# A change to a kernel

A Trainium2 kernel in raw Bass. Each change is traced through the code before it is run; then its result is given, and at the end why.

## The kernel

This version passes the check below. Parts that the changes do not touch are left out, as marked.

~~~python
import concourse.bass as bass
from concourse import mybir
from contextlib import ExitStack
class Chain:
    def __init__(self, engine, sem, base=0):
        self.engine, self.sem, self.base, self.n = engine, sem, base, 0
    def link(self, instruction):
        self.n += 1
        instruction.then_inc(self.sem, 1)
        self.engine.wait_ge(self.sem, self.base + self.n)
def reuse(engine, sem, n):
    if not (isinstance(n, int) and n == 0):
        engine.wait_ge(sem, n)
def at(k, each, offset):
    return k * each + offset
# ... lines 16 to 25 left out
def gnn_kernel(nc, x, src, dst, edge, W1, b1, g1, be1, W2, b2, g2, be2, W3, b3, eps1, out):
# ... lines 27 to 32 left out
    ds = bass.ds
    P = 128
    NODES, D = x.shape
    EDGES = edge.shape[0]
    EPS = 1e-5
    TG = 5
    EG = TG * P
    S = 5
    G = EDGES // EG
    SB = G // S
    WIN = 48
    NW = -(-NODES // WIN)
    HC = TG * D
    NP = 125
    NT = NODES // NP
    CT = 4
    CN = CT * NP
    PT = S * CT
    PIECES = NT // PT
    CHUNKS = NT // CT
    TABLE_POOL = 3 * NODES // 4
    BODY = 4 * S
    BODIES = G // BODY
# ... lines 56 to 61 left out
    x_v = x.rearrange("(p t) c -> p t c", p=NP)
# ... lines 63 to 65 left out
    counts_dram = nc.dram_tensor("counts_scratch", (NODES,), fp32, kind="Internal").ap()
    shares_dram = nc.dram_tensor("shares_scratch", (NODES,), fp32, kind="Internal").ap()
# ... lines 68 to 70 left out
    ctx = ExitStack()
    with ctx:
        def sb(where, name, shape, dt=fp32):
            return where.enter_context(nc.sbuf_tensor(name, shape, dt))
        in_use = []
        def sem(name):
            in_use.append(nc.alloc_semaphore(name))
            return in_use[-1]
        def sems(name):
            return [sem(f"{name}{s}") for s in range(S)]
# ... lines 81 to 84 left out
        steps = ctx.enter_context(nc.semaphore("steps"))
        def carry_wait(engine):
            engine.sem_inc(steps, 1)
        gathered_x = [ctx.enter_context(nc.semaphore(f"gathered_x{s}")) for s in range(2 * S)]
        gathered_x1 = [ctx.enter_context(nc.semaphore(f"gathered_x1{s}")) for s in range(2 * S)]
        gathered_general = ctx.enter_context(nc.semaphore("gathered_general"))
        table = sb(ctx, "table", [P, NODES + WIN])
        x_nodes = sb(ctx, "x_nodes", [NP, NT * D])
        src_idx = sb(ctx, "src_idx", [P, (SB + 1) * S * TG], int32)
        rel5 = sb(ctx, "rel5", [P, G, TG])
        base_all = sb(ctx, "base_all", [P, G])
        base_row = sb(ctx, "base_row", [1, SB, 8], int32)
        idx_ring = sb(ctx, "idx_ring", [P, S, TG], int32)
        ident = sb(ctx, "ident", [P, P])
        halves = sb(ctx, "halves", [P, P])
        window = sb(ctx, "window", [P, WIN])
        flag = sb(ctx, "flag", [1, 1], int32)
# ... lines 102 to 118 left out
        PS = ctx.enter_context(nc.psum_tensor("PS", [P, 8, 512], fp32))
        def banks(first, n, parts, cols):
            return PS[0:parts, first:first + n, :].rearrange("p b c -> p (b c)")[:, 0:cols]
        WORD = 4
        TABLE_AT = 16512
        table_bytes = table[0:D, 0:NODES].bitcast(mybir.dt.uint8)
        x3 = x_nodes[:, :].rearrange("p (t c) -> p t c", c=D)
        table_t = table[:, 0:NODES].rearrange("f (p t) -> f t p", t=NT)
        idx_flat = idx_ring[:, :, :].rearrange("p s j -> p (s j)")
        EVERY = S
        PERIODS = BODY // EVERY
        COPIED_SLOT = EVERY + 4
        BY_DVE, BY_ACT = 4, 3
        STEP = 32
# ... lines 133 to 140 stand in the diff
            return [dve.snap(reg, min_val=0, max_val=NODES - 1) for reg in pair_regs[two]]
# ... lines 142 to 164 left out
        s_x = sem("s_x")
# ... lines 166 to 169 left out
        with ExitStack() as here:
# ... lines 171 to 191 left out
                    def _(sp):
                        sp.dma_start(src_rows[:, :], src_v).then_inc(s_src, 16)
                        sp.dma_start(dst_rows[:, :], dst_v).then_inc(s_dst, 16)
                        sp.dma_start(base_in[:, :], first_v, allow_slow_non_contiguous=True).then_inc(s_first, 16)
                        sp.dma_start(x_nodes[:, :], x_v.rearrange("p t c -> p (t c)")).then_inc(s_x, 16)
                        sp.wait_ge(at_made, 2)
                        sp.dma_start(copied_at_dram, at_rows[:, :, :]).then_inc(copied_at_stored, 16)
# ... lines 199 to 225 left out
                    def _(pe):
                        pe.wait_ge(s_ident, 1)
                        for q in range(S):
                            pe.wait_ge(src_float, q + 1)
                            if q >= 2:
                                pe.wait_ge(pieces_taken, q - 1)
                            turn_indices(pe, q, q, index_tiles(src_rows), pieces_put)
# ... lines 233 to 254 left out
            Z = sb(here, "Z", [P, RING, TG, 2 * D])
# ... lines 256 to 260 left out
            off = sb(here, "off", [P, 1])
# ... lines 262 to 267 stand in the diff
            dst_taken = sem("dst_taken")
# ... lines 269 to 275 left out
            count_added = sem("count_added")
# ... lines 277 to 279 left out
            zt_taken = sem("zt_taken")
            dense_done = sem("dense_done")
# ... lines 282 to 291 left out
            with nc.Block() as block:
                @block.sync
                def _(sp):
                    def body(k, slots):
                        for s in range(slots):
                            if isinstance(k, int) and k == 0 and s == RING:
                                sp.wait_ge(copied_at_stored, 16)
                                for row in range(2):
                                    sp.dma_start(copied_at[row * PERIODS:(row + 1) * PERIODS, :, :],
                                                 copied_at_dram[1:, row, :].rearrange("(k t) p -> t k p", t=PERIODS)
                                                 ).then_inc(copied_at_loaded, 16)
# ... lines 303 to 309 stand in the diff
                        r = g % RING
                        if g >= RING:
# ... lines 312 to 322 stand in the diff
                    for q in range(S):
# ... lines 324 to 339 left out
                    def turn_rows(k, s):
# ... lines 341 to 351 stand in the diff
                        pe.wait_ge(zt_taken, at(k, BODY, s + 1))
                        if ab == 0:
# ... lines 354 to 357 left out
                        if alone:
                            nc.tensor.matmul(PS[D:P, bank, 0:HC], W1_sb[:, :], ZT[:, s % 2, HC:2 * HC],
# ... lines 360 to 377 stand in the diff
                    pe.wait_ge(var_in, 1)
# ... lines 379 to 381 left out
                def _(act):
# ... lines 383 to 386 left out
                    def body(k, slots):
                        for s in range(slots):
                            act.wait_ge(rows_done, at(k, BODY, s + 1))
                            wait_at(act, dense_done, k, BODY, s - 1)
# ... lines 391 to 396 stand in the diff
                    act.dma_start(h_dram[G - 1], h_ring[0:D, 2, :]).then_inc(h_stored[2], 16)
# ... lines 398 to 402 left out
                def _(dve):
# ... lines 404 to 435 left out
                    def one_hot(k, s):
                        wait_at(dve, dense_done, k, BODY, s + 1 - 10)
                        nc.vector.tensor_tensor(
                            hot[:, s // 2 % 5, s % 2, :, :], window[:, :].unsqueeze(1).to_broadcast([P, TG, WIN]),
                            rel5[:, ds(at(k, BODY, s), 1), :].rearrange("p g t -> p (g t)").unsqueeze(2)
# ... lines 441 to 448 stand in the diff
                        for c in range(2):
                            nc.vector.bn_stats(stats[:, ds(at(k, 120, 12 * q + 6 * c), 6)],
                                               PS[:, bank + c, 0:HC]).then_inc(stats_done, 1)
# ... lines 452 to 457 left out
                    def body(k, slots):
                        firsts = {}
                        for q in range(slots // 2):
                            for t in range(-(-2 * q // S), (2 * q + 1) // S + 1):
                                firsts[t] = load_pair_windows(dve, at(k, 4, t), t % 2)
                            one_hot(k, 2 * q + 2)
# ... lines 464 to 469 stand in the diff
                            dve.wait_ge(dense_done, G)
                            nc.vector.bn_stats(stats[:, 6 * (G - 1):6 * G], PS[:, bank, 0:HC]).then_inc(stats_done, 1)
                            count(k, 2 * q, firsts[0])
                            dve.wait_ge(h_stored[q % 5], 32 * k)
                            nc.vector.tensor_scalar(h_ring[0:D, q % 5, :].rearrange("p (c e) -> p c e", c=2),
                                                    PS[0:D, bank:bank + 2, 0:HC], b1c[0:D, :], None,
                                                    ALU.add).then_inc(h_ready, 1)
# ... lines 477 to 482 stand in the diff
                    dve.wait_ge(mean_put, 1)
# ... lines 484 to 496 left out
        def pass_b(here):
            hT = sb(here, "hT", [P, 5, EG])
            mT = sb(here, "mT", [P, 5, EG])
            msg = sb(here, "msg", [P, 5, TG, 2, D])
            hot = sb(here, "hot", [P, 5, 2, TG, WIN])
# ... lines 502 to 504 left out
            rows_dve = sem("rows_dve")
            rows_act = sem("rows_act")
# ... lines 507 to 518 stand in the diff
                        for q in range(slots // 2):
# ... lines 520 to 581 left out
                def _(dve):
# ... lines 583 to 601 left out
                    def body(k, slots):
# ... lines 603 to 610 left out
                        for q in range(slots // 2):
                            pair = (2 * (q - BEHIND), 2 * (q - BEHIND) + 1)
                            one_hot(k, q + 1, 1 if slots < BODY and q + 1 == slots // 2 else 2)
                            load_behind(pair)
# ... lines 615 to 642 stand in the diff
            silu_done = sem("gb_silu_done")
            turned = sem("gb_turned")
            msg_ready = sem("gb_msg_ready")
            hot_ready = sem("gb_hot_ready")
# ... lines 647 to 653 stand in the diff
                def _(sp):
                    with sp.If(sp.value_load(flag[0:1, 0:1], min_val=0, max_val=1) > 0):
                        with sp.Fori(0, G) as g:
                            sp.wait_ge(silu_done, g + 1)
                            sp.dma_start(h_slot[:, :], h_dram[g]).then_inc(h_in, 16)
                @block.scalar
                def _(act):
                    with act.If(act.value_load(flag[0:1, 0:1], min_val=0, max_val=1) > 0):
                        act.sem_inc(silu_done, 1)
                        with act.Fori(0, G) as g:
                            act.wait_ge(h_in, g * 16 + 16)
                            act.wait_ge(turned, g + 1)
                            act.activation(silu_slot[:, :], h_slot[:, :], ACT.Silu, bias=shift_col[0:D, :],
                                           scale=scale_col[0:D, :]).then_inc(silu_done, 1)
# ... lines 668 to 674 stand in the diff
                            pe.wait_ge(silu_done, g + 2)
# ... lines 676 to 682 left out
                            carry_wait(pe)
                            with pe.Fori(0, NW) as w:
# ... lines 685 to 704 stand in the diff
                            outside(dve, chain, cur, rel5[:, ds(g, 1), :].rearrange("p a t -> p (a t)"),
                                    base_all[:, ds(g, 1)], P)
                            carry_wait(dve)
                            with dve.Fori(0, NW) as w:
# ... lines 709 to 714 left out
                                dve.wait_ge(hot_ready, g * NW + w + 1)
                                nc.vector.tensor_scalar(cur[:, 0, :], cur[:, 0, :], -float(WIN), None,
# ... lines 717 to 724 stand in the diff
        def halves_of(put, i):
# ... lines 726 to 744 left out
        def shares_of(var, i):
            return var[:, i * PT:(i + 1) * PT].unsqueeze(2).to_broadcast(wide_z)
# ... lines 747 to 754 stand in the diff
            root = sb(here, "root_n", [D, 1])
            act_ring = sb(here, "act_ring", [D, S, CN])
# ... lines 757 to 773 stand in the diff
# ... lines 774 to 788 left out
# ... lines 789 to 809 stand in the diff
                        else:
                            sp.wait_ge(x1_by_dve, i + 1 - POOL_PIECES)
                        sp.dma_start(x1_v[:, i * PT * D:(i + 1) * PT * D],
                                     x_nodes[:, i * PT * D:(i + 1) * PT * D]).then_inc(x1_stored, 16)
# ... lines 814 to 825 stand in the diff
# ... lines 826 to 832 left out
                    for i in range(POOL_PIECES):
# ... lines 834 to 836 left out
                        nc.gpsimd.tensor_tensor(piece(i), piece(i), shares_of(var_z, i),
# ... lines 838 to 860 stand in the diff
                                pe.wait_ge(h2_ready, (i - 1) * S + s + 1)
                            nc.tensor.matmul(PS[0:D, s, 0:CN].rearrange("f (t p) -> f t p", t=CT),
                                             W2_sb[:, :], table_t[:, ds((i * S + s) * CT, CT), :],
                                             start=True, stop=True).then_inc(h2_put, 1)
# ... lines 865 to 868 left out
                    for i in range(PIECES):
                        if i >= 2:
                            pe.wait_ge(n_z_ready, i - 1)
                        for s in range(S):
                            pe.wait_ge(act_ready[s], i + 1)
                            for t in range(CT):
                                last = nc.tensor.transpose(halves_of(PS, i)[:, s * CT + t, :],
                                                           act_ring[:, s, t * NP:(t + 1) * NP], ident[0:D, 0:D])
# ... lines 877 to 892 stand in the diff
                            carry_wait(act)
                            act.activation(table_t[0:D, ds((i * S + s) * CT, CT), :],
                                           PS[0:D, s, 0:CN].rearrange("f (t p) -> f t p", t=CT),
                                           ACT.Identity, bias=b2c[:, :]).then_inc(h2_ready, 1)
# ... lines 897 to 919 left out
                    deviation(PIECES - 2, PIECES - 1)
# ... lines 921 to 931 stand in the diff
                        nc.vector.tensor_tensor(sums, sums, shares[D:P, n, :], ALU.mult).then_inc(means_done, 1)
                    def turn(i):
                        for s in range(S):
                            k = i * S + s
                            dve.wait_ge(h2_ready, k + 1)
                            nc.vector.bn_stats(stats[:, ds(k * 6, 6)], table_t[0:D, ds(k * CT, CT), :]
                                               ).then_inc(h2_stats, 1)
# ... lines 939 to 970 left out
        with ExitStack() as here:
# ... lines 972 to 975 left out
            SUMS = 4
# ... lines 977 to 980 left out
            dve_copied = sem("dve_copied")
            act_copied = sem("act_copied")
# ... lines 983 to 992 left out
            def by_engine(k, s):
# ... lines 994 to 1011 stand in the diff
                return table_t[0:D, c * CT:(c + 1) * CT, :].rearrange("f (u a) p -> f u a p", a=2)[:, :, odd, :]
            with nc.Block() as block:
                @block.sync
                def _(sp):
                    def load(k, s):
                        wait_at(sp, sum_put, k, BODY, s + 1 - RING)
                        sp.dma_start(E[:, s % RING, :, :], edge_v[at(k, BODY, s)]).then_inc(e_loaded[s % RING], 16)
                    def body(k, slots):
                        for s in range(slots):
                            load(k, s)
                    all_bodies(sp, body)
# ... lines 1023 to 1089 left out
                def _(act):
                    def body(k, slots):
                        for s in range(slots):
                            act.wait_ge(sum_put, at(k, BODY, s + 1))
                            wait_at(act, summed, k, BODY, s + 1 - RING)
# ... lines 1095 to 1103 stand in the diff
                    act.wait_ge(x1T_odd, CHUNKS)
                    act.wait_ge(x1T_even, CHUNKS)
# ... lines 1106 to 1108 left out
                def _(dve):
# ... lines 1110 to 1120 left out
                    def body(k, slots):
                        for s in range(slots):
                            if s % S == 0:
                                load_windows(dve, at(k, 4, s // S))
                                firsts = windows_of_turn(dve)
                            if not (slots < BODY and s + AHEAD >= slots):
# ... lines 1127 to 1135 stand in the diff
                    nc.vector.tensor_scalar(W3T[0:D, :], W3T[0:D, :], eps1c[0:D, :], None, ALU.mult)
# ... lines 1137 to 1160 left out
                def _(sp):
                    with sp.If(sp.value_load(flag[0:1, 0:1], min_val=0, max_val=1) > 0):
                        with sp.Fori(0, G) as g:
                            sp.wait_ge(msg_ready, g + 1)
                            sp.dma_start(E[:, :, :], edge_v[g]).then_inc(e_in, 16)
# ... lines 1166 to 1177 left out
                def _(act):
                    with act.If(act.value_load(flag[0:1, 0:1], min_val=0, max_val=1) > 0):
                        act.sem_inc(msg_ready, 1)
                        with act.Fori(0, G) as g:
                            act.wait_ge(sum_in, g + 1)
                            act.wait_ge(added, g * NW + 1)
                            act.activation(msg[:, :, :], E[:, :, :], ACT.Relu).then_inc(msg_ready, 1)
# ... lines 1185 to 1246 left out
                def _(sp):
                    for i in range(PIECES):
                        sp.wait_ge(y_ready, i + 1)
                        sp.dma_start(out_v[:, i * PT * D:(i + 1) * PT * D],
                                     x_nodes[:, i * PT * D:(i + 1) * PT * D]).then_inc(y_stored, 16)
                    sp.wait_ge(y_stored, 16 * PIECES)
                @block.tensor
                def _(pe):
                    for i in range(PIECES):
                        if i >= 2:
                            pe.wait_ge(biased, i - 1)
                        for t in range(PT):
                            last = nc.tensor.matmul(halves_of(PS, i)[:, t, :], table_t[:, i * PT + t, :], W3T[:, :],
                                                    start=True, stop=True)
                        last.then_inc(lin_put, 1)
# ... lines 1262 to 1321 left out
~~~

## The check

Each version is built for the chip and then run in the instruction-level simulator with its race detector on. The run must end, and the outputs must be finite and agree with the reference within bounds. A version can fail by a data race, a semaphore race, a deadlock, NaN or inf, wrong values, a read of memory that it has not written, or a refusal by the build. The simulator fills memory that was never written with NaN and refuses most reads of bytes that still belong to an earlier tile.

## Change 1, to the kernel above

~~~diff
--- before.py
+++ after.py
@@ -133,8 +133,33 @@
         copied_at = sb(ctx, "copied_at", [2 * PERIODS, BODIES, P], int32)
         copied_at_stored = ctx.enter_context(nc.semaphore("copied_at_stored"))
         copied_at_loaded = ctx.enter_context(nc.semaphore("copied_at_loaded"))
+        counts_out = ctx.enter_context(nc.semaphore("counts_out"))
+        shares_out = ctx.enter_context(nc.semaphore("shares_out"))
         copied_at_dram = nc.dram_tensor("copied_at_scratch", (SB, 2, P), int32, kind="Internal").ap()
         COPIED = [g for g in range(COPIED_SLOT, G, EVERY)]
+        def copy_rows(engine, kind, row, k, T, step, copy, to, copied):
+            row = PERIODS * row + T
+            _, columns = nc.values_load_multi_w_load_instructions(
+                copied_at[row:row + 1, ds(at(k, 1, 0), 1), step * STEP:(step + 1) * STEP].rearrange("o a n -> o (a n)"),
+                [kind], min_val=TABLE_AT, max_val=TABLE_AT + WORD * (NODES - 1),
+                skip_runtime_bounds_check_because="src holds numbers of nodes")
+            for n, column in enumerate(columns):
+                last = copy(to[:, T % 2, step * STEP + n:step * STEP + n + 1].bitcast(mybir.dt.uint8),
+                            table_bytes[:, ds(column - TABLE_AT, WORD)])
+            if step == P // STEP - 1:
+                last.then_inc(copied, 1)
+        def by_act(to, of):
+            return nc.scalar.activation(to, of, ACT.Copy)
+        def by_dve(to, of):
+            return nc.vector.tensor_copy(to, of)
+        def outside(dve, chain, cur, rel, base, parts):
+            one = cur[:, 1, :]
+            chain.link(nc.vector.tensor_scalar(cur[:, 0, :], rel, 0.0, None, ALU.is_lt))
+            chain.link(nc.vector.tensor_scalar(one, rel, float(WIN - 1), None, ALU.is_gt))
+            chain.link(nc.vector.tensor_tensor(cur[:, 0, :], cur[:, 0, :], one, ALU.add))
+            chain.link(nc.vector.tensor_scalar(one, rel, base, 1.0, ALU.add, ALU.add))
+            chain.link(nc.vector.tensor_tensor(cur[:, 0, :], cur[:, 0, :], one, ALU.mult))
+            chain.link(nc.vector.tensor_scalar(cur[:, 0, :], cur[:, 0, :], -1.0, None, ALU.add))
         window_regs = [nc.vector.alloc_register(f"window_reg{s}") for s in range(S)]
         pair_regs = [[nc.vector.alloc_register(f"window_reg_{two}_{s}") for s in range(S)] for two in range(2)]
         def pair_windows(dve, two):
@@ -262,6 +287,37 @@
             var = sb(here, "var", [P, 1])
             ones_bf = sb(here, "ones_bf", [P, D], bf16)
             hot = sb(here, "hot_a", [P, 5, 2, TG, WIN], bf16)
+            rows_dve = sb(here, "a_rows_by_dve", [D, 2, P])
+            rows_act = sb(here, "a_rows_by_act", [D, 2, P])
+            hot_out = sb(here, "hot_outside", [P, TG, WIN], bf16)
+            cur_out = sb(here, "cur_outside", [P, 2, TG])
+            A_COPIED_SLOT = BODY + 4
+            TURN_FROM = 2
+            dve_copied = sem("a_dve_copied")
+            act_copied = sem("a_act_copied")
+            x_put = sem("a_x_put")
+            x_ready = sem("a_x_ready")
+            sums_zeroed = sem("sums_zeroed")
+            counts_done = sem("counts_done")
+            ga_hot_ready = sem("ga_hot_ready")
+            ga_summed = sem("ga_summed")
+            ga_added = sem("ga_added")
+            ga_moved_on = sem("ga_moved_on")
+            ga_chain = sem("ga_chain")
+            def by_engine(k, s):
+                return s % EVERY == COPIED_SLOT % EVERY and not (isinstance(k, int) and k * BODY + s < A_COPIED_SLOT)
+            def copied_count(k, s):
+                return at(k, PERIODS, (s - COPIED_SLOT % EVERY) // EVERY - (PERIODS - 1))
+            def chunks_of(k, s):
+                if not (isinstance(k, int) and k == 0):
+                    return ()
+                return [c for c in (2 * (s - TURN_FROM), 2 * (s - TURN_FROM) + 1) if 0 <= c < CHUNKS]
+            def xT_put(c, odd):
+                return PS[odd * D:(odd + 1) * D, 1 + 2 * (c % 2), P:P + 2 * NP].rearrange("f (u p) -> f u p", p=NP)
+            def xT_rows(c, odd):
+                return table_t[0:D, c * CT:(c + 1) * CT, :].rearrange("f (u a) p -> f u a p", a=2)[:, :, odd, :]
+            def copies_in_turn(k, s):
+                return EVERY * (PERIODS - 1) <= s if isinstance(k, int) and k == 0 else k is not BODIES
             dst_float = sem("dst_float")
             first_float = sem("first_float")
             dst_put = sem("dst_put")
@@ -303,7 +359,9 @@
                             wait_at(sp, rows_done, k, BODY, s + 1 - RING)
                             sp.dma_start(Z[:, s % RING, :, D:2 * D], edge_v[at(k, BODY, s)]).then_inc(e_loaded[s % RING], 16)
                     all_bodies(sp, body)
-                    sp.wait_ge(s_x, 16)
+                    sp.wait_ge(counts_done, 1)
+                    sp.dma_start(counts_dram.rearrange("(o n) -> o n", o=1), table[D:D + 1, 0:NODES]).then_inc(counts_out, 16)
+                    sp.wait_ge(sums_zeroed, 1)
                 @block.gpsimd
                 def _(pool):
                     for g in range(G):
@@ -312,11 +370,15 @@
                             pool.wait_ge(rows_done, g + 1 - RING)
                             carry_wait(pool)
                         for j in range(TG):
+                            if g >= A_COPIED_SLOT and g in COPIED and j in (BY_DVE, BY_ACT):
+                                continue
                             n = g * TG + j
                             nc.gpsimd.indirect_dma_start(
                                 out=Z[:, r, j, 0:D], out_offset=None, in_=x,
                                 in_offset=bass.IndirectOffsetOnAxis(ap=src_idx[:, n:n + 1], axis=0)
                             ).then_inc(gathered[r], 16)
+                    pool.wait_ge(counts_out, 16)
+                    nc.gpsimd.memset(table[D:P, :], 0.0).then_inc(sums_zeroed, 1)
                 @block.tensor
                 def _(pe):
                     pe.wait_ge(dst_float, 1)
@@ -341,11 +403,38 @@
                         r = s % RING
                         wait_at(pe, zt_taken, k, BODY, s - 1)
                         pe.wait_ge(e_loaded[r], at(k, 32, 16 * (s // RING) + 16))
-                        pe.wait_ge(gathered[r], at(k, 32 * TG, 16 * TG * (s // RING) + 16 * TG))
+                        put = banks(2 * (s % 2), 2, P, EG)
+                        own = (BY_DVE, BY_ACT) if by_engine(k, s) else ()
+                        for j, copied, rows in ((BY_DVE, dve_copied, rows_dve), (BY_ACT, act_copied, rows_act)):
+                            if j in own:
+                                pe.wait_ge(copied, copied_count(k, s))
+                                nc.tensor.matmul(put[D:P, j * P:(j + 1) * P], Z[:, r, j, D:2 * D], ident[:, :],
+                                                 start=True, stop=True)
+                                nc.tensor.matmul(put[0:D, j * P:(j + 1) * P], ident[0:D, 0:D],
+                                                 rows[:, s // EVERY % 2 ^ 1, :], start=True, stop=True)
+                        pe.wait_ge(gathered[r], gathered_by(k, s))
                         for j in range(TG):
-                            last = nc.tensor.transpose(banks(2 * (s % 2), 2, P, EG)[:, j * P:(j + 1) * P],
-                                                       Z[:, r, j, :], ident[:, :])
+                            if j not in own:
+                                last = nc.tensor.transpose(put[:, j * P:(j + 1) * P], Z[:, r, j, :], ident[:, :])
                         last.then_inc(rows_done, 1)
+                    def gathered_by(k, s):
+                        if s % EVERY != COPIED_SLOT % EVERY:
+                            return at(k, 32 * TG, 16 * TG * (s // RING) + 16 * TG)
+                        if isinstance(k, int):
+                            g = k * BODY + s
+                            return sum(48 if c >= A_COPIED_SLOT else 16 * TG for c in range(g % RING, g + 1, RING))
+                        return at(k, 2 * 48, 48 * (s // RING + 1) + 2 * (16 * TG - 48))
+                    def turn_x(k, s):
+                        for c in chunks_of(k, s):
+                            if c >= 2:
+                                pe.wait_ge(x_ready, 2 * (c - 1))
+                            else:
+                                pe.wait_ge(s_x, 16)
+                            for u in range(2):
+                                last = nc.tensor.transpose(PS[:, 1 + 2 * (c % 2), P + u * NP:P + (u + 1) * NP],
+                                                           x_nodes[:, (4 * c + 2 * u) * D:(4 * c + 2 * u + 2) * D],
+                                                           ident[0:NP, 0:NP])
+                            last.then_inc(x_put, 1)
                     def dense(k, s, alone):
                         q, ab = s // 2, s % 2
                         bank = 4 + 2 * (q % 2)
@@ -360,18 +449,31 @@
                                              start=True, stop=True)
                         pe.wait_ge(hot_ready, at(k, BODY, s + 1))
                         for j in range(TG):
-                            last = nc.tensor.matmul(PS[0:D, bank + ab, HC:HC + WIN], ones_bf[:, :],
+                            last = nc.tensor.matmul(PS[D:P, bank + ab, HC:HC + WIN], ones_bf[:, :],
                                                     hot[:, q % 5, ab, j, :], start=(j == 0), stop=(j == TG - 1))
                         last.then_inc(dense_done, 1)
                     def body(k, slots):
                         for s in range(slots):
                             if not (slots < BODY and s == slots - 1):
                                 turn_rows(k, s + 1)
+                            turn_x(k, s)
                             dense(k, s, slots < BODY and s == slots - 1)
                     turn_rows(0, 0)
                     all_bodies(pe, body)
                     pe.wait_ge(count_added, G)
                     pe.wait_ge(h_ready, PAIRS + 1)
+                    with pe.If(pe.value_load(flag[0:1, 0:1], min_val=0, max_val=1) > 0):
+                        pe.sem_inc(ga_summed, 1)
+                        with pe.Fori(0, G) as g:
+                            pe.wait_ge(ga_moved_on, g * NW + 1)
+                            carry_wait(pe)
+                            with pe.Fori(0, NW) as w:
+                                pe.wait_ge(ga_hot_ready, g * NW + w + 1)
+                                pe.wait_ge(ga_added, g * NW + w + 1)
+                                for j in range(TG):
+                                    last = nc.tensor.matmul(PS[D:P, 1, 0:WIN], ones_bf[:, :], hot_out[:, j, :],
+                                                            start=(j == 0), stop=(j == TG - 1))
+                                last.then_inc(ga_summed, 1)
                     pe.wait_ge(mean_in, 1)
                     nc.tensor.matmul(PS[:, 6, 0:1], halves[:, :], moments[:, 0:1], start=True,
                                      stop=True).then_inc(mean_put, 1)
@@ -391,6 +493,16 @@
                             act.activation(ZT[:, s % 2, :], banks(2 * (s % 2), 2, P, EG), ACT.Copy).then_inc(zt_taken, 1)
                             if s % 2 == 1 and not (isinstance(k, int) and k == 0 and s == 1):
                                 store(k, s // 2 - 1)
+                            for c in chunks_of(k, s):
+                                act.wait_ge(x_put, c + 1)
+                                for odd in range(2):
+                                    act.activation(xT_rows(c, odd), xT_put(c, odd), ACT.Copy).then_inc(x_ready, 1)
+                            if slots == BODY and s % EVERY < P // STEP and copies_in_turn(k, s):
+                                if isinstance(k, int) and s == EVERY * (PERIODS - 1):
+                                    act.wait_ge(x_ready, 2 * CHUNKS)
+                                    act.wait_ge(copied_at_loaded, 32)
+                                copy_rows(act, mybir.EngineType.Activation, 1, k, s // EVERY, s % EVERY, by_act, rows_act,
+                                          act_copied)
                     all_bodies(act, body)
                     store(BODIES, 1)
                     act.wait_ge(h_ready, PAIRS + 1)
@@ -441,8 +553,19 @@
                             .to_broadcast([P, TG, WIN]), ALU.is_equal).then_inc(hot_ready, 1)
                     def count(k, s, firsts):
                         wait_at(dve, count_added, k, BODY, s)
-                        nc.vector.tensor_tensor(table[0:D, ds(firsts[s % S], WIN)], table[0:D, ds(firsts[s % S], WIN)],
-                                                PS[0:D, 4 + s % 4, HC:HC + WIN], ALU.add).then_inc(count_added, 1)
+                        nc.vector.tensor_tensor(table[D:P, ds(firsts[s % S], WIN)], table[D:P, ds(firsts[s % S], WIN)],
+                                                PS[D:P, 4 + s % 4, HC:HC + WIN], ALU.add).then_inc(count_added, 1)
+                    def copy_steps(k, q):
+                        steps = P // STEP * PERIODS
+                        for n in range(q * steps * 2 // BODY, (q + 1) * steps * 2 // BODY):
+                            T, step = n // (P // STEP), n % (P // STEP)
+                            if isinstance(k, int):
+                                if T < PERIODS - 1:
+                                    continue
+                                if step == 0:
+                                    dve.wait_ge(x_ready, 2 * CHUNKS)
+                                    dve.wait_ge(copied_at_loaded, 32)
+                            copy_rows(dve, mybir.EngineType.DVE, 0, k, T, step, by_dve, rows_dve, dve_copied)
                     def pair(k, q, firsts):
                         bank = 4 + 2 * (q % 2)
                         dve.wait_ge(dense_done, at(k, BODY, 2 * q + 2))
@@ -464,6 +587,8 @@
                             pair(k, q, firsts)
                             if 2 * q + 3 < slots or slots == BODY:
                                 one_hot(k, 2 * q + 3)
+                            if slots == BODY:
+                                copy_steps(k, q)
                         if slots < BODY:
                             q = slots // 2
                             bank = 4 + 2 * (q % 2)
@@ -477,6 +602,32 @@
                     one_hot(0, 0)
                     one_hot(0, 1)
                     all_bodies(dve, body)
+                    dve.wait_ge(count_added, G)
+                    with dve.If(dve.value_load(flag[0:1, 0:1], min_val=0, max_val=1) > 0):
+                        dve.sem_inc(ga_added, 1)
+                        dve.sem_inc(ga_moved_on, 1)
+                        with dve.Fori(0, G) as g:
+                            chain = Chain(dve, ga_chain, g * 6)
+                            dve.wait_ge(ga_moved_on, g * NW + 1)
+                            outside(dve, chain, cur_out, rel5[:, ds(g, 1), :].rearrange("p a t -> p (a t)"),
+                                    base_all[:, ds(g, 1)], P)
+                            carry_wait(dve)
+                            with dve.Fori(0, NW) as w:
+                                dve.wait_ge(ga_summed, g * NW + w + 1)
+                                dve.wait_ge(ga_moved_on, g * NW + w + 1)
+                                nc.vector.tensor_tensor(
+                                    hot_out[:, :, :], window[:, :].unsqueeze(1).to_broadcast([P, TG, WIN]),
+                                    cur_out[:, 0, :].unsqueeze(2).to_broadcast([P, TG, WIN]),
+                                    ALU.is_equal).then_inc(ga_hot_ready, 1)
+                                dve.wait_ge(ga_hot_ready, g * NW + w + 1)
+                                nc.vector.tensor_scalar(cur_out[:, 0, :], cur_out[:, 0, :], -float(WIN), None,
+                                                        ALU.add).then_inc(ga_moved_on, 1)
+                                dve.wait_ge(ga_summed, g * NW + w + 2)
+                                dve.wait_ge(ga_added, g * NW + w + 1)
+                                nc.vector.tensor_tensor(table[D:P, ds(w * WIN, WIN)], table[D:P, ds(w * WIN, WIN)],
+                                                        PS[D:P, 1, 0:WIN], ALU.add).then_inc(ga_added, 1)
+                        dve.wait_ge(ga_added, G * NW + 1)
+                    dve.sem_inc(counts_done, 1)
                     chain = Chain(dve, a_chain)
                     dve.wait_ge(stats_done, G)
                     nc.vector.bn_aggr(moments[:, :], stats[:, :]).then_inc(mean_in, 1)
@@ -507,12 +658,22 @@
             hot_ready = sem("hot_ready")
             summed = sem("summed")
             added = sem("added")
+            counts = sb(here, "counts", [NP, NT])
+            counts_in = sem("counts_in")
+            shares_made = sem("shares_made")
+            count_chain = sem("count_chain")
             DVE_TILES = 2
             BEHIND = 2
             def turned_rows(q, by_act):
                 bank, tiles = 2 * (q % 2) + by_act, TG - DVE_TILES if by_act else DVE_TILES
                 return PS[:, bank, 0:tiles * P].rearrange("p (j a c) -> p j a c", j=tiles, a=2)
             with nc.Block() as block:
+                @block.gpsimd
+                def _(pool):
+                    pool.dma_start(counts[:, :], counts_dram.rearrange("(p t) -> p t", p=NP)).then_inc(counts_in, 16)
+                    pool.wait_ge(shares_made, 1)
+                    pool.dma_start(shares_dram.rearrange("(p t) -> p t", p=NP), counts[:, :]).then_inc(shares_out, 16)
+                    pool.wait_ge(shares_out, 16)
                 @block.sync
                 def _(sp):
                     def body(k, slots):
@@ -615,28 +776,27 @@
                             add_behind(pair[0])
                             take(k, q, 2)
                             add_behind(pair[1])
+                            if isinstance(k, int) and k == 0 and q == 5:
+                                make_shares()
                         if slots < BODY:
                             last = range(2 * (slots // 2 - BEHIND), slots)
                             take(k, slots // 2, 1)
                             load_behind(last)
                             for s in last:
                                 add_behind(s)
+                    def make_shares():
+                        chain = Chain(dve, count_chain)
+                        dve.wait_ge(counts_in, 16)
+                        chain.link(nc.vector.tensor_scalar(counts[:, :], counts[:, :], 1.0, None, ALU.max))
+                        nc.vector.reciprocal(counts[:, :], counts[:, :]).then_inc(shares_made, 1)
                     one_hot(0, 0, 2)
                     all_bodies(dve, body)
         with ExitStack() as here:
             pass_b(here)
-        def outside(dve, chain, cur, rel, base, parts):
-            one = cur[:, 1, :]
-            chain.link(nc.vector.tensor_scalar(cur[:, 0, :], rel, 0.0, None, ALU.is_lt))
-            chain.link(nc.vector.tensor_scalar(one, rel, float(WIN - 1), None, ALU.is_gt))
-            chain.link(nc.vector.tensor_tensor(cur[:, 0, :], cur[:, 0, :], one, ALU.add))
-            chain.link(nc.vector.tensor_scalar(one, rel, base, 1.0, ALU.add, ALU.add))
-            chain.link(nc.vector.tensor_tensor(cur[:, 0, :], cur[:, 0, :], one, ALU.mult))
-            chain.link(nc.vector.tensor_scalar(cur[:, 0, :], cur[:, 0, :], -1.0, None, ALU.add))
         with ExitStack() as here:
             h_slot = sb(here, "h_slot", [D, EG])
             silu_slot = sb(here, "silu_slot", [D, EG])
-            msg = sb(here, "msg_g", [P, TG, 2 * D])
+            msg = sb(here, "msg_g", [P, TG, D])
             hot = sb(here, "hot_g", [P, TG, WIN])
             cur = sb(here, "cur_g", [P, 2, TG])
             h_in = sem("gb_h_in")
@@ -647,7 +807,6 @@
             summed = sem("gb_summed")
             added = sem("gb_added")
             moved_on = sem("gb_moved_on")
-            ones_set = sem("gb_ones_set")
             gb_chain = sem("gb_chain")
             with nc.Block() as block:
                 @block.sync
@@ -668,7 +827,6 @@
                 @block.tensor
                 def _(pe):
                     with pe.If(pe.value_load(flag[0:1, 0:1], min_val=0, max_val=1) > 0):
-                        pe.wait_ge(ones_set, 1)
                         pe.sem_inc(turned, 1)
                         pe.sem_inc(summed, 1)
                         with pe.Fori(0, G) as g:
@@ -685,20 +843,19 @@
                                 pe.wait_ge(hot_ready, g * NW + w + 1)
                                 pe.wait_ge(added, g * NW + w + 1)
                                 for j in range(TG):
-                                    last = nc.tensor.matmul(PS[:, 1, 0:WIN], msg[:, j, :], hot[:, j, :],
+                                    last = nc.tensor.matmul(PS[D:P, 1, 0:WIN], msg[:, j, :], hot[:, j, :],
                                                             start=(j == 0), stop=(j == TG - 1))
                                 last.then_inc(summed, 1)
                 @block.vector
                 def _(dve):
                     with dve.If(dve.value_load(flag[0:1, 0:1], min_val=0, max_val=1) > 0):
-                        nc.vector.memset(msg[:, :, 0:D], 1.0).then_inc(ones_set, 1)
                         dve.sem_inc(added, 1)
                         dve.sem_inc(moved_on, 1)
                         dve.sem_inc(msg_ready, 1)
                         with dve.Fori(0, G) as g:
                             chain = Chain(dve, gb_chain, g * 6)
                             dve.wait_ge(turned, g + 2)
-                            nc.vector.tensor_copy(msg[:, :, D:2 * D],
+                            nc.vector.tensor_copy(msg[:, :, :],
                                                   PS[:, 2, 0:HC].rearrange("p (t c) -> p t c", c=D)
                                                   ).then_inc(msg_ready, 1)
                             dve.wait_ge(moved_on, g * NW + 1)
@@ -717,8 +874,8 @@
                                                         ALU.add).then_inc(moved_on, 1)
                                 dve.wait_ge(summed, g * NW + w + 2)
                                 dve.wait_ge(added, g * NW + w + 1)
-                                nc.vector.tensor_tensor(table[:, ds(w * WIN, WIN)], table[:, ds(w * WIN, WIN)],
-                                                        PS[:, 1, 0:WIN], ALU.add).then_inc(added, 1)
+                                nc.vector.tensor_tensor(table[D:P, ds(w * WIN, WIN)], table[D:P, ds(w * WIN, WIN)],
+                                                        PS[D:P, 1, 0:WIN], ALU.add).then_inc(added, 1)
         wide_z = [NP, PT, D]
         def piece(i):
             return x3[:, i * PT:(i + 1) * PT, :]
@@ -747,8 +904,6 @@
         clear_semaphores()
         with ExitStack() as here:
             QUARTER = NODES // 4
-            x_ring = sb(here, "x_ring", [NP, S, CT, D])
-            counts = sb(here, "counts", [NP, NT])
             shares = sb(here, "shares", [P, 4, QUARTER])
             stats = sb(here, "stats_n", [D, CHUNKS * 6])
             moments = sb(here, "moments_n", [D, 2])
@@ -757,17 +912,9 @@
             square = sb(here, "square_n", [NP, 2, PT, D])
             mean_z = sb(here, "mean_z_n", [NP, PT])
             var_z = sb(here, "var_z_n", [NP, NT])
-            x_loaded = sems("x_loaded")
-            x_turned = sems("x_turned")
-            counts_out = sem("counts_out")
-            counts_in = sem("counts_in")
-            shares_made = sem("shares_made")
-            shares_out = sem("shares_out")
             shares_in = [sem(f"shares_in{n}") for n in range(4)]
             means_done = sem("means_done")
             last_mean_done = sem("last_mean_done")
-            count_chain = sem("count_chain")
-            xT_ready = sems("xT_ready")
             h2_put = sem("h2_put")
             h2_ready = sem("h2_ready")
             h2_stats = sem("h2_stats")
@@ -789,21 +936,9 @@
             x1_by_dve = sem("x1_by_dve")
             x1_stored = sem("x1_stored")
             POOL_PIECES = 2
-            def x_rows(i, s, odd):
-                return table_t[0:D, ds((i * S + s) * CT, CT), :].rearrange("f (u a) p -> f u a p", a=2)[:, :, odd, :]
-            def x_put(s, odd):
-                return PS[odd * D:(odd + 1) * D, s, 0:2 * NP].rearrange("f (u p) -> f u p", p=NP)
             with nc.Block() as block:
                 @block.sync
                 def _(sp):
-                    def turn(i):
-                        for s in range(S):
-                            reuse(sp, x_turned[s], i)
-                            sp.dma_start(x_ring[:, s, :, :], x_v[:, ds((i * S + s) * CT, CT), :]
-                                         ).then_inc(x_loaded[s], 16)
-                    turn(0)
-                    with sp.Fori(1, PIECES) as i:
-                        turn(i)
                     for i in range(PIECES):
                         if i < POOL_PIECES:
                             sp.wait_ge(x1_by_pool, i + 1)
@@ -814,12 +949,6 @@
                     sp.wait_ge(x1_stored, 16 * PIECES)
                 @block.gpsimd
                 def _(pool):
-                    pool.dma_start(counts_dram.rearrange("(o n) -> o n", o=1), table[0:1, 0:NODES]).then_inc(counts_out, 16)
-                    pool.wait_ge(counts_out, 16)
-                    pool.dma_start(counts[:, :], counts_dram.rearrange("(p t) -> p t", p=NP)).then_inc(counts_in, 16)
-                    pool.wait_ge(shares_made, 1)
-                    pool.dma_start(shares_dram.rearrange("(p t) -> p t", p=NP), counts[:, :]).then_inc(shares_out, 16)
-                    pool.wait_ge(shares_out, 16)
                     for n in (3, 0, 1, 2):
                         pool.dma_start(shares[D:P, n, :],
                                        shares_dram[n * QUARTER:(n + 1) * QUARTER].partition_broadcast(D)
@@ -838,23 +967,8 @@
                                                 ALU.mult).then_inc(x1_by_pool, 1)
                 @block.tensor
                 def _(pe):
-                    def turn(i):
-                        for s in range(S):
-                            pe.wait_ge(x_loaded[s], i * 16 + 16)
-                            reuse(pe, xT_ready[s], i * 2)
-                            carry_wait(pe)
-                            for u in range(2):
-                                last = nc.tensor.transpose(PS[:, s, u * NP:(u + 1) * NP],
-                                                           x_ring[:, s, 2 * u:2 * u + 2, :].rearrange("p t c -> p (t c)"),
-                                                           ident[0:NP, 0:NP])
-                            last.then_inc(x_turned[s], 1)
-                    turn(0)
-                    with pe.Fori(1, PIECES) as i:
-                        turn(i)
                     pe.wait_ge(means_done, 3)
                     pe.wait_ge(last_mean_done, 1)
-                    for s in range(S):
-                        pe.wait_ge(xT_ready[s], 2 * PIECES)
                     def turn(i):
                         for s in range(S):
                             if not isinstance(i, int):
@@ -877,16 +991,6 @@
                             last.then_inc(act_turned[s], 1)
                 @block.scalar
                 def _(act):
-                    act.wait_ge(counts_out, 16)
-                    def turn(i):
-                        for s in range(S):
-                            act.wait_ge(x_turned[s], i + 1)
-                            carry_wait(act)
-                            for odd in range(2):
-                                act.activation(x_rows(i, s, odd), x_put(s, odd), ACT.Copy).then_inc(xT_ready[s], 1)
-                    turn(0)
-                    with act.Fori(1, PIECES) as i:
-                        turn(i)
                     def turn(i):
                         for s in range(S):
                             act.wait_ge(h2_put, i * S + s + 1)
@@ -921,11 +1025,7 @@
                     deviation(PIECES - 1, PIECES)
                 @block.vector
                 def _(dve):
-                    chain = Chain(dve, count_chain)
                     nc.vector.tensor_scalar(eps1c[:, :], eps_c[:, :], 1.0, None, ALU.add)
-                    dve.wait_ge(counts_in, 16)
-                    chain.link(nc.vector.tensor_scalar(counts[:, :], counts[:, :], 1.0, None, ALU.max))
-                    nc.vector.reciprocal(counts[:, :], counts[:, :]).then_inc(shares_made, 1)
                     for n in range(3):
                         sums = table[D:P, n * QUARTER:(n + 1) * QUARTER]
                         dve.wait_ge(shares_in[n], 16)
@@ -994,18 +1094,6 @@
                 return s % EVERY == COPIED_SLOT % EVERY and not (isinstance(k, int) and k * BODY + s < COPIED_SLOT)
             def copied_count(k, s):
                 return at(k, PERIODS, (s - COPIED_SLOT % EVERY) // EVERY)
-            def copy_rows(engine, kind, row, k, s, copy, to, copied):
-                T = s // EVERY
-                step = s % EVERY
-                row = PERIODS * row + T
-                _, nodes = nc.values_load_multi_w_load_instructions(
-                    copied_at[row:row + 1, ds(at(k, 1, 0), 1), step * STEP:(step + 1) * STEP].rearrange("o a n -> o (a n)"),
-                    [kind], min_val=TABLE_AT, max_val=TABLE_AT + WORD * (NODES - 1), skip_runtime_bounds_check_because="src holds numbers of nodes")
-                for n, node in enumerate(nodes):
-                    last = copy(to[:, T % 2, step * STEP + n:step * STEP + n + 1].bitcast(mybir.dt.uint8),
-                                table_bytes[:, ds(node - TABLE_AT, WORD)])
-                if step == P // STEP - 1:
-                    last.then_inc(copied, 1)
             def x1_put(c, odd):
                 return PS[odd * D:(odd + 1) * D, c % S, 0:2 * NP].rearrange("f (u p) -> f u p", p=NP)
             def x1_rows(c, odd):
@@ -1095,9 +1183,8 @@
                             act.activation(msg[:, s % RING, :, :].rearrange("p t c -> p (t c)"), PS[:, s % SUMS, 0:HC],
                                            ACT.Relu).then_inc(msg_ready, 1)
                             if slots == BODY and s % EVERY < P // STEP:
-                                copy_rows(act, mybir.EngineType.Activation, 1, k, s, by_act, rows_act, act_copied)
-                    def by_act(to, of):
-                        return act.activation(to, of, ACT.Copy)
+                                copy_rows(act, mybir.EngineType.Activation, 1, k, s // EVERY, s % EVERY, by_act, rows_act,
+                                          act_copied)
                     for c in range(CHUNKS):
                         act.wait_ge(x1_turned, c + 1)
                         act.activation(x1_rows(c, 0), x1_put(c, 0), ACT.Copy).then_inc(x1T_even, 1)
@@ -1127,9 +1214,7 @@
                                 one_hot(k, s + AHEAD)
                             add(k, s, firsts[s % S])
                             if slots == BODY and s % EVERY < P // STEP:
-                                copy_rows(dve, mybir.EngineType.DVE, 0, k, s, by_dve, rows_dve, dve_copied)
-                    def by_dve(to, of):
-                        return nc.vector.tensor_copy(to, of)
+                                copy_rows(dve, mybir.EngineType.DVE, 0, k, s // EVERY, s % EVERY, by_dve, rows_dve, dve_copied)
                     for c in range(CHUNKS):
                         dve.wait_ge(x1_turned, c + 1)
                         nc.vector.tensor_copy(x1_rows(c, 1), x1_put(c, 1)).then_inc(x1T_odd, 1)
~~~

### Trace

**Step 1. Hunks in order.**
- Shared part: semaphores `counts_out`, `shares_out`; `copy_rows`, `by_act`, `by_dve`, `outside` move up.
- Pass A names: `rows_dve`, `rows_act`, `hot_out`, `cur_out`, new semaphores, index helpers.
- Pass A SP and Pool: SP stores counts from `table[D:D+1]`; Pool skips two gathers per copied group, then zeroes `table[D:P]`.
- Pass A PE: matmuls replace two transposes; `turn_x` into banks 1 and 3; counts go to `PS[D:P]`; a guarded `ga` loop.
- Pass A ACT and DVE: x rows into `table[0:D]`, column copies, `ga` loop, `counts_done`.
- Pass B: Pool loads counts and stores shares; DVE `make_shares`.
- General pass B: `msg` loses its ones; sums only in `D:P`.
- Node pass: x loads, turns and counts work removed.
- Last pass: `copy_rows` calls take `T` and `step`.

**Step 2. Which copy belongs to which group?** `PERIODS` is 4 and `COPIED_SLOT` is 9, so copy (k, T) is for g = 20k + 9 + 5T. The first kept copy is k=0, T=3: g=24, which equals `A_COPIED_SLOT`. PE at k=1, s=4 waits for `copied_count` = 4 + 0 - 3 = 1 and reads `rows[:, 0 ^ 1, :]`, half 1; T=3 writes half 1. At s=9 the count is 2 and the half is 0, matching (1, T=0). The numbering agrees.

**Step 3. Gather counts.** Two ring uses per body at `32 * TG` give RING = 10. Slots 4 and 14 use ring entry 4. For k=0 they give 80 and 160. At k=1, s=4 the formula gives 96 + 48 + 64 = 208, and Pool has issued 80 + 80 + 48 = 208. At s=14 it gives 256, also right. The last integer body takes the explicit sum over all groups of that ring entry. No intermediate count is used: each wait equals everything issued so far on its entry.

**Step 4. Are `rows` overwritten too early?** Copy T reuses the half of T-2, consumed at slot 5T-1. ACT starts at slot 5T after `rows_done` of 20k+5T+1, beyond that consumer. DVE takes n in [1.6q, 1.6(q+1)) with both bounds rounded down: T=1 starts at q=3 after `dense_done` 8, consumer slot 4; T=2 at q=5 after 12, consumer 9; T=3 at q=8 after 18, consumer 14. PE matmuls complete in order, so these closed waits cover the reads.

**Step 5. Can PE and the copiers block each other?** PE at group 24 needs DVE's q=9 of body 0, which needs `dense_done` 20 only, already issued before group 24. For k=1, group 29 needs n 0 to 3, done at q=2 after dense 25. Group 39 (slot 19) needs q=7, after dense 36. Every copy needs earlier dense work than its consumer, so no cycle forms.

**Step 6. x turning.** Chunks c = 2(s-2), 2(s-2)+1 begin at s=2. `table_t` and NP=125 suggest a chunk count that must fit 36 by s=19; the exact node count is unseen, and the copies beginning at s=15 wait for all `2 * CHUNKS`, so CHUNKS must fit 26 or ACT at slot 15 would wait on its own later work. With NODES = 10000 it is 20; input sizes are left out. Chunk c waits `x_ready` 2(c-1), so chunk c-2 is copied. Chunk 0 waits `s_x` 16, replacing SP's removed wait. Column order: chunk element 4c+2u+a lies at partition half a, and `xT_rows` stores it at the same (u, a).

**Step 7. Bank sharing.** Rows of slot s use banks 2(s%2) and the first 128 columns of the next; x uses columns 128 to 377 of banks 1 and 3. No bytes overlap. But at s=2 PE writes chunk 0 to bank 1 after `turn_rows(3)`, which waits only for `zt_taken` 2, while ACT's read of slot 2 covers banks 0 and 1. No semaphore orders that pair; `dense(2)` waits for `zt_taken` 3 only afterwards. Chunk 3 in bank 3 against ACT slot 3 is the same. The Trainium skill's PSUM page says same bank and quadrant by two engines at once collides even at disjoint columns. An actual overlap needs ACT's 640-column copy to last past the dense work of slot 1 and five transposes of slot 3, so it is possible but unlikely in time. The other direction is held: ACT cannot enter slot 3 until `x_put` of both chunks. This point remains open.

**Step 8. The replaced transposes.** `Z[:, r, j, D:2*D]` against `ident` gives [64, 128] at partitions 64 on; `ident[0:D, 0:D]` against `rows` gives the low half. Both are start and stop alone; no neighbouring group in banks 0 to 3 accumulates, so cleared bits harm nothing. Skipped `Z[..., 0:D]` parts are never read in those groups.

**Step 9. Counts.** The five-matmul group now clears bits on quadrants 2 and 3 of its bank; the printed h matmul there is a single start-stop. DVE reads and writes partitions D:P on both operands. `counts_done` follows `count_added` G or `ga_added` G*NW+1. SP stores row D, Pool waits `counts_out` 16 and only then zeroes D:P, and SP holds the block for `sums_zeroed`. Pass B's sums start from zero.

**Step 10. The `ga` loop.** Initial increments of 1 match waits g*NW+w+1; DVE waits `ga_summed` at w+2, PE's initial 1 plus its own. `ga_chain` advances 6 per g, as `outside` links six times. Bank 1 is free, since `h_ready` PAIRS+1 follows all dense work. The producer of `flag` is left out, so its place before this read is not shown; `count_added` G puts the read after all earlier DVE work.

**Step 11. Shares and removed blocks.** Pool loads `counts_dram` after its own `counts_out` wait; `make_shares` waits `counts_in` and chains max before reciprocal; the store waits `shares_made` and ends on `shares_out`. The node pass then broadcasts from settled DRAM. Every removed increment (`x_loaded`, `x_turned`, `xT_ready`, `ones_set`) loses its waits too in the printed lines. `table[0:D]` is untouched by the general pass, now D:P; pass B's add lines are unseen. Extra SBUF is about 2.6 KiB in pass A, with no formable total.

**Step 12. Weighing.** Counts, parities, waits and byte-level orders all close. The one unclosed place is PE against ACT in banks 1 and 3, which would be reported as a bank conflict if unordered sharing counts; the bytes are disjoint and the timing keeps them apart. The riskiest new access is the column copy from `table[0:D]`, closed by `wait_ge(x_ready, 2 * CHUNKS)`. A pass is forecast, with the bank conflict as the likeliest failure.

Verdict before the run: it passes the check (chance of passing: 60 in 100).

### Result

The version failed with a data race.

~~~text
PsumBankConflict: PSUM bank conflict (core 0): Activation READ(PS) and the earlier PE WRITE(PS) both use PSUM bank 1, partitions 0-31, and nothing orders them: the earlier instruction is PE instruction #90 and engine Activation is only synchronized with PE instructions through #76.
Prior Instruction I-10373 :  PE Matmult out=[dt.float32@PS_set+765:[[4096, 128], [1, 125]]] in=[dt.float32@ident_set:[[128, 125], [1, 125]], dt.float32@x_nodes_set+128:[[6400, 125], [1, 128]]] start_tensor_calc=True stop_tensor_calc=True is_transpose=True tile_size=(128, 128) tile_position=(0, 0)  update:S[a_x_put]++1
Current Instruction I-11361 : ACT Activation wait:S[dense_done]>=1 out=[dt.float32@ZT_set:[[1280, 128], [1, 640]]] in=[dt.float32@PS_set:[[4096, 128], [1, 640]], 0, 1, 0] func=ActivationFunctionType.Copy  update:S[zt_taken]++1
~~~

## Trying a fix

Step 7 found this. Instruction I-10373 writes PS+765, which is bank 1, column 253: chunk 0, `u` = 1, in slot 2. I-11361 is the slot 2 `ZT` copy (`dense_done` >= 1), and `turn_x` lacks `zt_taken` >= 3. Also unordered: `turn_rows(k, s)` against the x copies of slot s - 2.

~~~diff
--- before.py
+++ after.py
@@ -403,4 +403,6 @@
                         r = s % RING
                         wait_at(pe, zt_taken, k, BODY, s - 1)
+                        for c in chunks_of(k, s - 2):
+                            pe.wait_ge(x_ready, 2 * c + 2)
                         pe.wait_ge(e_loaded[r], at(k, 32, 16 * (s // RING) + 16))
                         put = banks(2 * (s % 2), 2, P, EG)
@@ -426,4 +428,6 @@
                         return at(k, 2 * 48, 48 * (s // RING + 1) + 2 * (16 * TG - 48))
                     def turn_x(k, s):
+                        if chunks_of(k, s):
+                            pe.wait_ge(zt_taken, s + 1)
                         for c in chunks_of(k, s):
                             if c >= 2:
~~~

With `zt_taken` at s + 1, the row copy of slot s ends before x is written; `x_put` already holds back the next one. With `x_ready` at 2c + 2, the x copies of slot s - 2 end before rows s reuse their bank. Both waits name work that ACT can finish from earlier PE output, so no cycle forms. Left-out lines and the untested guarded loop, column copies and later passes may still hide a fault. Chance of passing: 80 in 100.

The patched version passed the check.

The run confirms the two waits together; no run tested either hunk alone, and the patched version was not run on a chip. The patch cures the fault and keeps the whole change. It gives up overlap: both x chunks of a slot wait for ACT's `ZT` copy, though only one shares a bank pair with it, and `turn_rows` likewise waits for both chunks' copies. The printed code shows no other place to mend.

## Why change 1 failed

The Trainium skill's PSUM page gives the rule: two engines may not touch one bank and quadrant at the same time, even in disjoint columns, so a semaphore has to order them. Before the change PE wrote, in the printed lines of this pass's group loop, only row transposes to banks 0 to 3. Slots alternate between two bank pairs, and the `zt_taken` wait in `turn_rows` freed a pair before its next use.

A chip could be harmed: the page reports an error and wrong data when such accesses overlap. Whether they overlap in this kernel was not run.

The trace in hindsight. Step 7 found the exact pair and wrote "No semaphore orders that pair", then dismissed it as "possible but unlikely in time"; step 12 forecast a pass. The stated check uses a race detector, so a missing order decides, not duration.

Step 7's "The other direction is held" is also too broad. `turn_rows(0, 4)` waits `zt_taken` 3 and writes bank 1. ACT posts that before its chunk 0 copies from bank 1, and the `x_ready` wait came later, in `turn_x`. That pair was unordered too, though no run reported it; the `x_ready` wait that the patched version adds to `turn_rows` closes it. The chunk 3 pair named in step 7 is closed in the patched version by `zt_taken` 4.

Step 5 mixes a group's number with a count: q = 2 of k = 1 waits for `dense_done` 26 and q = 7 for 36; its conclusion holds. Step 6's limit of 26 chunks should be 28, since slot 15's chunks are copied before its wait on `x_ready`. Step 11's 2.6 KiB is 2568 bytes per partition, about 2.5 KiB; nothing rests on it.

To carry over. When a change places new PE writes in spare columns of a PSUM bank whose same quadrants another engine reads or writes, find for each pair, in both directions, the semaphore waits that order them; disjoint columns or likely timing do not replace it.
